# A change to a kernel

A Trainium2 kernel in raw Bass. Each change is traced through the code before it is run; then its result is given, and at the end why.

## The inputs

The reference program's inputs, by name, type and shape:

~~~text
x: float32 [32, 100, 256]
ctx_1024: float32 [32, 361, 256]
mask_BxS2_bk0: bool [32, 361]
L0_attn_WQ: float32 [16, 256, 64]
L0_attn_WK: float32 [16, 256, 64]
L0_attn_WV_down: float32 [16, 256, 64]
L0_attn_WV_up: float32 [16, 64, 256]
L0_xattn_q_w: float32 [256, 256]
L0_xattn_q_b: float32 [256]
L0_xattn_kv_w: float32 [256, 512]
L0_xattn_kv_b: float32 [512]
L0_xattn_proj_w: float32 [256, 256]
L0_xattn_proj_b: float32 [256]
L0_ffn_router_w: float32 [8, 256]
L0_ffn_gate_w: float32 [8, 704, 256]
L0_ffn_up_w: float32 [8, 704, 256]
L0_ffn_down_w: float32 [8, 256, 704]
~~~

## The kernel

This version passes the check below. Parts that the changes do not touch are left out, as marked.

~~~python
# ... lines 1 to 4 stand in the diff
F32R = mybir.dt.float32r
U8 = mybir.dt.uint8
U32 = mybir.dt.uint32
I32 = mybir.dt.int32
ALU = mybir.AluOpType
ACT = mybir.ActivationFunctionType
AX_X = mybir.AxisListType.X
B, S, E = 32, 100, 256
KE = E // 128
EPS = 1e-5
N1, D1 = 16, 64
C1 = N1 * D1 // 128
GB = 4
G1 = B // GB
GS = GB * S
# ... lines 20 to 23 left out
PR = 96
# ... lines 25 to 30 left out
X, FF = 8, 704
FC = -(-FF // 128)
QF = FF // 2
SLOTS = 128
NT = (B * S + X * (SLOTS - 1)) // SLOTS
CT = B * S // SLOTS
def wait(eng, sem, value):
    if isinstance(value, int) and value <= 0:
# ... lines 39 to 45 stand in the diff
        bank = [ctx.enter_context(nc.psum_tensor(f"a_bank{i}", [128, 512], F32)) for i in range(8)]
        q_ps, k_ps = bank[0], bank[1]
        score_ps = [bank[2], bank[3]]
        share_ps, v_ps = bank[4], bank[5]
# ... lines 50 to 77 stand in the diff
        exp_done, diag_ready, sums_ready, share_ready = (sem(n) for n in ("a_exp_done", "a_diag_ready", "a_sums_ready", "a_share_ready"))
        shareT_ready, shareT_evac, v_ready, v_scaled = (sem(n) for n in ("a_shareT_ready", "a_shareT_evac", "a_v_ready", "a_v_scaled"))
# ... lines 80 to 111 stand in the diff
                wait(sp, added, GB * g)
                sp.dma_start(x_nat[:, :, :], x_of[g]).then_inc(x_in, 16)
            def store(g):
# ... lines 115 to 135 stand in the diff
                    wait(pe, masked, 2 * n - 1 + i)
                    for b in (2 * i, 2 * i + 1):
                        last = pe.matmul(score_ps[i][0:S, 2 * S * (b % 2):2 * S * (b % 2) + 2 * S],
# ... lines 139 to 157 stand in the diff
                    last = pe.matmul(delta_ps[b // 2][0:S, E * (b % 2):E * (b % 2) + E], vT[:, c % 2, S * b:S * b + S],
# ... lines 159 to 171 stand in the diff
                    rows = slice(64 * h, 64 * h + 64)
                    last = act.activation(q_blk[rows, c % 2, :, h, :], q_ps[rows, 0:GS].rearrange("p (b s) -> p b s", b=GB),
                                          ACT.Copy, scale=D1 ** -0.5)
# ... lines 175 to 181 stand in the diff
                    act.wait_ge(max_ready, 2 * n + 1 + i)
                    for b in range(GB):
                        last = act.activation(probs[:, c % 2, i, b, :], scores[:, c % 2, i, b, :], ACT.Exp,
# ... lines 185 to 205 stand in the diff
            pool.memset(half[:, :], -0.5).then_inc(half_set, 1)
            pool.wait_ge(half_set, 1)
            pool.memset(q_blk[:, :, :, :, :], 0.0).then_inc(half_set, 1)
            pool.wait_ge(consts_in, 32)
# ... lines 210 to 216 stand in the diff
                    low = below[:, :].unsqueeze(1).to_broadcast([S, GB, S])
                    dve.scalar_tensor_tensor(out=dead[:, i], in0=sc, scalar=0.0, in1=low,
                                             op0=ALU.is_equal, op1=ALU.max).then_inc(dead_found, 1)
                wait(dve, exp_done, n - 1)
                for i in range(2):
                    dve.wait_ge(dead_found, 2 * n + 1 + i)
                    sc = score_ps[i][0:S, 0:GS].rearrange("s (b t) -> s b t", b=GB)
                    dve.scalar_tensor_tensor(out=scores[:, c % 2, i], in0=dead[:, i], scalar=BELOW, in1=sc,
                                             op0=ALU.mult, op1=ALU.add).then_inc(masked, 1)
                for i in range(2):
# ... lines 227 to 233 stand in the diff
                dve.reciprocal(inv[:, :, :], total[:, c % 2]).then_inc(sums_ready, 1)
                wait(dve, shareT_ready, n - 1)
                dve.wait_ge(sums_ready, 2 * n + 2)
# ... lines 237 to 253 stand in the diff
                                             op0=ALU.mult, op1=ALU.add).then_inc(added, 1)
                for b in range(GB):
                    dve.wait_ge(added, GB * g + b + 1)
                    dve.bn_stats(stats[:, b, :], y[:, b, :]).then_inc(stats_done, 1)
                dve.wait_ge(stats_done, 2 * GB * g + GB)
                dve.memset(pause[:, :], 0.0)
                for b in range(GB):
# ... lines 261 to 267 stand in the diff
                for b in range(GB):
# ... lines 269 to 277 stand in the diff
        SC = S2 + S2 % 2
        raw = lambda t: t.bitcast(F32)
        sb = lambda name, shape, dt=F32: ctx.enter_context(nc.sbuf_tensor(name, shape, dt))
        sem = lambda name: ctx.enter_context(nc.semaphore(name))
        bank = [ctx.enter_context(nc.psum_tensor(f"b_bank{i}", [128, 512], F32)) for i in range(8)]
        front_ps, stream_ps, exp_ps, o_ps, misc_ps = bank[0], bank[1:4], bank[4:6], bank[6], bank[7]
        ident = sb("b_ident", [128, 128])
        q_bias, k_bias = sb("b_q_bias", [PR, 3]), sb("b_k_bias", [PR, 3])
        v_bias = mem["v_bias"]
        wk_hi, wk_lo = (sb(f"b_wk_{n}", [128, KE, 3 * PR], F32R) for n in ("hi", "lo"))
        wv_hi, wv_lo = (sb(f"b_wv_{n}", [128, KE, E], F32R) for n in ("hi", "lo"))
# ... lines 289 to 296 left out
        c_hi, c_lo = (sb(f"b_c_{n}", [128, 2, KE, SC], F32R) for n in ("hi", "lo"))
        x1_T = mem["x1_T"]
        q_T = mem["q_T"]
        qT_hi, qT_lo = (sb(f"b_qT_{n}", [PR, 3, S], F32R) for n in ("hi", "lo"))
        q_hi, q_lo = (sb(f"b_q_{n}", [PR + 2, 2, N2 * S], F32R) for n in ("hi", "lo"))
        k_hi, k_lo = (sb(f"b_k_{n}", [PR + 2, 2, 3, SC], F32R) for n in ("hi", "lo"))
        v = mem["v"].rearrange("c a (i h d) -> c a i h d", i=3, h=N2)
        neg_max = sb("b_neg_max", [125, len(TILES)])
        max_hi, max_lo = (sb(f"b_max_{n}", [8, 2, 125], F32R) for n in ("hi", "lo"))
        probs = mem["probs"]
        o_raw, inv, o_T = (mem[n][:, 0, :] for n in ("o_raw", "inv", "o_T"))
        y = sb("b_y", [S, 2, E])
        pause = sb("b_pause", [1, 1])
        stats, mv = sb("b_stats", [S, 6]), sb("b_mv", [S, 2, 2])
        veps, rstd, half = sb("b_veps", [S, 1]), sb("b_rstd", [S, 1]), sb("b_half", [S, 1])
        x2_T = mem["x2_T"]
        best, value, first = sb("b_best", [S, 1]), sb("b_value", [S, X]), sb("b_first", [S, 1])
        zeros = mem["zeros"][:, 0, :]
        zeros_out = sem("b_zeros_out")
        consts_in, mask_read, mask_made, mask_out, ones_set = (sem(n) for n in (
            "b_consts_in", "b_mask_read", "b_mask_made", "b_mask_out", "b_ones_set"))
        x1_in, mask_in, max_in = ([sem(f"b_{n}{p}") for p in range(2)] for n in ("x1_in", "mask_in", "max_in"))
        ctx_in = sem("b_ctx_in")
        res_in, x2_out = sem("b_res_in"), [sem(f"b_x2_out{p}") for p in range(2)]
        x1T_ready, x1T_evac, q_ready, q_evac, q_split, blk_ready = (sem(n) for n in (
            "b_x1T_ready", "b_x1T_evac", "b_q_ready", "b_q_evac", "b_q_split", "b_blk_ready"))
        w_hi_made, w_split, c_hi_made, c_split, k_hi_made, max_hi_made = (sem(n) for n in (
            "b_w_hi_made", "b_w_split", "b_c_hi_made", "b_c_split", "b_k_hi_made", "b_max_hi_made"))
        k_ready, k_evac, v_ready, v_evac, score_ready, max_done = (sem(n) for n in (
            "b_k_ready", "b_k_evac", "b_v_ready", "b_v_evac", "b_score_ready", "b_max_done"))
        maxT_ready, maxT_evac, shifted_ready, exp_done = (sem(n) for n in (
            "b_maxT_ready", "b_maxT_evac", "b_shifted_ready", "b_exp_done"))
        o_ready, o_evac, sums_ready, inv_ready, o_normed, y_ready = (sem(n) for n in (
            "b_o_ready", "b_o_evac", "b_sums_ready", "b_inv_ready", "b_o_normed", "b_y_ready"))
        added, stats_done, var_ready, rstd_ready, x2_ready = (sem(n) for n in (
            "b_added", "b_stats_done", "b_var_ready", "b_rstd_ready", "b_x2_ready"))
        x2T_ready, x2T_evac, logits_ready, picked = (sem(n) for n in (
            "b_x2T_ready", "b_x2T_evac", "b_logits_ready", "b_picked"))
        def run(eng, position):
            for b in range(4):
                position(b, b % 2)
            with eng.Fori(2, B // 2 - 1) as pair:
                for p in range(2):
                    position(2 * pair + p, p)
            for b in range(B - 2, B + 2):
                position(b, b % 2)
        def live(b):
            return not isinstance(b, int) or 0 <= b < B
# ... lines 345 to 353 left out
        def _(sp):
            for dst, src in ((ident[:, :], io["ident"]), (q_bias[:, :], io["q_b"]), (k_bias[:, :], io["k_b"]),
# ... lines 356 to 358 left out
                sp.dma_start(dst, src).then_inc(consts_in, 16)
            sp.dma_start(mask_u8[:, :], io["mask"]).then_inc(mask_read, 16)
# ... lines 361 to 364 left out
            def load(b, p):
# ... lines 366 to 368 left out
                sp.dma_start(x1_nat[:, p, :], io["x1"][bass.ds(b * S, S), :]).then_inc(x1_in[p], 16)
                wait(sp, shifted_ready, 12 * (b - 1))
                for part in range(3):
                    sp.dma_start(raw(k_hi[MASK_ROW:MASK_ROW + 1, p, part, :]), io["mask_f"][bass.ds(b, 1), :]).then_inc(mask_in[p], 16)
            def load_context(b):
                if live(b):
                    wait(sp, c_split, b)
                    sp.dma_start(c_T, io["ctxT"][bass.ds(b, 1)].rearrange("a p k s -> (a p) k s")).then_inc(ctx_in, 16)
            def fetch(b):
                sp.dma_start(mem["gate_up"][:, bass.ds(b * FF, 2 * FF)], io["gate_up"][bass.ds(b * 64, 128), :])\
                  .then_inc(mem["gate_up_in"], 16)
            def position(b, p):
                if live(b) and p == 0 and not (isinstance(b, int) and b == 2 * (X * KE - 1)):
                    fetch(b)
                if live(b - 1):
                    wait(sp, added, b - 1)
                    sp.dma_start(x1_res[:, :], io["x1"][bass.ds((b - 1) * S, S), :]).then_inc(res_in, 16)
                if live(b - 2):
                    sp.wait_ge(x2_ready, b - 1)
                    sp.dma_start(io["x2"][bass.ds((b - 2) * S, S), :], y[:, p, :]).then_inc(x2_out[p], 16)
                load(b + 1, 1 - p)
                if live(b):
                    for i, (q, m) in enumerate(((q_hi, max_hi), (q_lo, max_lo))):
                        sp.wait_ge((max_hi_made, maxT_evac)[i], 2 * b + 2)
                        sp.dma_start(raw(q[MAX_ROW:MAX_ROW + 1, p, 0:1000]).rearrange("o (t w) -> o t w", t=8),
                                     raw(m[0:8, 0, 0:125])).then_inc(max_in[p], 16)
                        sp.dma_start(raw(q[MAX_ROW:MAX_ROW + 1, p, 1000:1600]).rearrange("o (t w) -> o t w", t=5),
                                     raw(m[0:5, 1, 0:120])).then_inc(max_in[p], 16)
# ... lines 397 to 404 left out
            for p in range(2):
                sp.wait_ge(x2_out[p], 16 * (B // 2))
        @block.gpsimd
        def _(pool):
            for n, (rows, value) in enumerate(ROWS):
                pool.memset(rows, value).then_inc(ones_set, 1)
                pool.wait_ge(ones_set, n + 1)
            pool.wait_ge(consts_in, 16 * 12)
            def position(b, p):
                if live(b):
                    wait(pool, shifted_ready, 12 * (b - 1))
                for i, (blk, q) in enumerate(((q_hi, qT_hi), (q_lo, qT_lo))):
                    if live(b):
                        pool.wait_ge(q_split, 2 * b + i + 1)
                        for part, (h0, n) in enumerate(PARTS):
                            cols = blk[0:PR, p, S * h0:S * (h0 + n)].rearrange("r (h s) -> r h s", h=n)
# ... lines 421 to 423 left out
                    if i == 0 and live(b - 2):
                        pool.wait_ge(var_ready, b - 1)
                        pool.tensor_tensor(rstd[:, :], veps[:, :], half[:, :], ALU.pow).then_inc(rstd_ready, 1)
            run(pool, position)
        @block.tensor
        def _(pe):
            pe.wait_ge(consts_in, 16 * 12)
            pe.wait_ge(ones_set, len(ROWS))
            pe.wait_ge(w_split, 2)
            def front(b, p):
                pe.wait_ge(x1_in[p], 8 * slot(b, p))
                wait(pe, q_evac, b)
# ... lines 436 to 440 left out
                for part in range(3):
# ... lines 442 to 445 left out
                    last.then_inc(k_ready, 1)
# ... lines 447 to 451 left out
                last.then_inc(q_ready, 1)
            def values(b, p):
                for i, (c0, n) in enumerate(CTX):
                    pe.wait_ge(k_evac, 3 * b + i + 1)
                    for j, (c, w) in enumerate(passes(c_hi, c_lo, wv_hi, wv_lo)):
                        for k in range(KE):
                            last = pe.matmul(stream_ps[i][0:n, 0:E], c[:, p, k, c0:c0 + n], w[:, k, :],
                                             start=(j == k == 0), stop=(j == 2 and k == KE - 1))
                    last.then_inc(v_ready, 1)
            def rows(b, p, t):
                part, col, w = TILES[t]
                if t == 0:
                    pe.wait_ge(k_evac, 3 * b + 3)
                    pe.wait_ge(mask_in[p], 24 * slot(b, p))
                pe.wait_ge(blk_ready, 6 * b + part + 1)
                if t < 3:
                    pe.wait_ge(v_evac, 3 * b + t + 1)
                else:
                    pe.wait_ge(max_done, 13 * b + t - 2)
                pe.matmul(stream_ps[t % 3][0:w, 0:SC], q_hi[0:MASK_ROW + 1, p, col:col + w],
                          k_hi[0:MASK_ROW + 1, p, part, :], start=True, stop=True).then_inc(score_ready, 1)
# ... lines 473 to 506 left out
            def project(b):
                pe.wait_ge(o_normed, b + 1)
                for quad in range(4):
                    last = pe.matmul(misc_ps[0:S, 0:E], o_T[:, S * quad:S * quad + S], wp[:, quad, :],
                                     start=(quad == 0), stop=(quad == 3))
                last.then_inc(y_ready, 1)
# ... lines 513 to 553 left out
        def _(act):
            def exps(b, r):
                part, col, w = RUNS[r]
                for j, (c0, n) in enumerate(CTX):
                    e = 3 * r + j
                    act.wait_ge(shifted_ready, 12 * b + e + 1)
                    act.activation(probs[0:n, j, col:col + w], exp_ps[e % 2][0:n, 0:w], ACT.Exp).then_inc(exp_done, 1)
# ... lines 561 to 605 left out
        def _(dve):
# ... lines 607 to 611 left out
            for i, (lo, hi, w) in enumerate(((wk_lo, wk_hi, mem["k_w"]), (wv_lo, wv_hi, mem["v_w"]))):
                dve.wait_ge(w_hi_made, i + 1)
                dve.tensor_tensor(lo[:, :, :], w, raw(hi[:, :, :]), ALU.subtract).then_inc(w_split, 1)
            def context_lo(b, p):
                if live(b):
                    dve.wait_ge(c_hi_made, b + 1)
                    wait(dve, v_ready, 3 * (b - 1))
                    dve.tensor_tensor(c_lo[:, p], c_T, raw(c_hi[:, p]), ALU.subtract).then_inc(c_split, 1)
            def keys_lo(b, p):
                wait(dve, shifted_ready, 12 * (b - 1))
                for part in range(3):
                    dve.wait_ge(k_hi_made, 3 * b + part + 1)
                    dve.scalar_tensor_tensor(out=k_lo[0:PR, p, part, :], in0=stream_ps[part][0:PR, 0:SC],
                                             scalar=k_bias[:, part:part + 1], in1=raw(k_hi[0:PR, p, part, :]),
                                             op0=ALU.add, op1=ALU.subtract).then_inc(k_evac, 1)
            def queries(b):
                dve.wait_ge(q_ready, b + 1)
                wait(dve, q_split, 2 * b)
                dve.tensor_tensor(q_T, front_ps[0:PR, 2 * S:5 * S].rearrange("r (t s) -> r t s", t=3),
                                  q_bias[:, :].unsqueeze(2).to_broadcast([PR, 3, S]), ALU.add).then_inc(q_evac, 1)
                dve.wait_ge(q_evac, b + 1)
# ... lines 633 to 635 left out
                dve.tensor_tensor(qT_lo[:, :, :], q_T, raw(qT_hi[:, :, :]), ALU.subtract).then_inc(q_split, 1)
            def maxima_lo(b, p):
# ... lines 638 to 640 left out
                dve.tensor_tensor(max_lo[0:5, 1, 0:120], o_ps[0:5, 128:248], raw(max_hi[0:5, 1, 0:120]),
                                  ALU.subtract).then_inc(maxT_evac, 1)
                dve.tensor_tensor(max_lo[0:8, 0, 0:125], o_ps[0:8, 0:125], raw(max_hi[0:8, 0, 0:125]),
                                  ALU.subtract).then_inc(maxT_evac, 1)
            def normalize(b, p):
                dve.wait_ge(rstd_ready, b + 1)
                dve.tensor_scalar(y[:, p, :], y[:, p, :], mv[:, p, 0:1], rstd[:, 0:1],
                                  ALU.subtract, ALU.mult).then_inc(x2_ready, 1)
            def pick(b):
                dve.wait_ge(logits_ready, b + 1)
                logits = misc_ps[0:S, 0:X]
                wait(dve, picked, 4 * b)
                dve.tensor_reduce(best[:, :], logits, AX_X, ALU.max).then_inc(picked, 1)
                dve.wait_ge(picked, 4 * b + 1)
                dve.scalar_tensor_tensor(out=value[:, :], in0=logits, scalar=best[:, 0:1], in1=rank[:, :],
                                         op0=ALU.is_equal, op1=ALU.add).then_inc(picked, 1)
                dve.wait_ge(picked, 4 * b + 2)
                dve.tensor_reduce(first[:, :], value[:, :], AX_X, ALU.max).then_inc(picked, 1)
                dve.wait_ge(picked, 4 * b + 3)
                dve.tensor_scalar(oh[:, bass.ds(b, 1), :], value[:, :].unsqueeze(1), first[:, 0:1], None,
                                  ALU.is_equal).then_inc(picked, 1)
            def biased(b, p):
                wait(dve, o_ready, b - 1)
                for i, (c0, n) in enumerate(CTX):
                    dve.wait_ge(v_ready, 3 * b + i + 1)
# ... lines 666 to 683 left out
            def add_up(b, p):
                dve.wait_ge(y_ready, b + 1)
                dve.wait_ge(res_in, 16 * (b + 1))
                wait(dve, x2T_ready, b - 1)
                if live(b - 2):
                    dve.wait_ge(x2_out[p], 8 * slot(b - 2, p))
                dve.tensor_tensor(y[:, p, :], misc_ps[0:S, 0:E], x1_res[:, :], ALU.add).then_inc(added, 1)
                dve.wait_ge(added, b + 1)
                dve.bn_stats(stats[:, :], y[:, p, :]).then_inc(stats_done, 1)
                dve.wait_ge(stats_done, 2 * b + 1)
                wait(dve, x2_ready, b - 1)
                dve.memset(pause[:, :], 0.0)
                dve.bn_aggr(mv[:, p, :], stats[:, :]).then_inc(stats_done, 1)
                dve.wait_ge(stats_done, 2 * b + 2)
                dve.tensor_scalar(veps[:, :], mv[:, p, 1:2], EPS, None, ALU.add).then_inc(var_ready, 1)
# ... lines 699 to 724 left out
def experts(nc, io, mem):
    gu, dn, oh, gu_in = mem["gate_up"], mem["down"], mem["choice"], mem["gate_up_in"]
    with ExitStack() as ctx:
        sb = lambda name, shape, dt=F32: ctx.enter_context(nc.sbuf_tensor(name, shape, dt))
        sem = lambda name: ctx.enter_context(nc.semaphore(name))
        bank = [ctx.enter_context(nc.psum_tensor(f"c_bank{i}", [128, 512], F32)) for i in range(8)]
# ... lines 731 to 755 left out
        veps, rstd, half = sb("c_veps", [SLOTS, 1]), sb("c_rstd", [SLOTS, 2]), sb("c_half", [SLOTS, 1])
        pause = sb("c_pause", [1, 1])
        consts_in, dn_in, half_set = (sem(n) for n in ("c_consts_in", "c_dn_in", "c_half_set"))
        x2_in = [sem(f"c_x2_in{i}") for i in range(4)]
        counted, math, slots_ready, experts_ready = (sem(n) for n in ("c_counted", "c_math", "c_slots_ready", "c_experts_ready"))
        numbered, scattered = sem("c_numbered"), sem("c_scattered")
        tile_in, out_out = [sem(f"c_tile_in{q}") for q in range(4)], [sem(f"c_out_out{p}") for p in range(2)]
        xT_ready, xT_evac, gate_ready, up_ready, silu_done, gated = (sem(n) for n in (
            "c_xT_ready", "c_xT_evac", "c_gate_ready", "c_up_ready", "c_silu_done", "c_gated"))
        hT_ready, hT_evac_a, hT_evac_b, y_ready = (sem(n) for n in (
            "c_hT_ready", "c_hT_evac_a", "c_hT_evac_b", "c_y_ready"))
        added, stats_done, var_ready, rstd_ready, out_ready = (sem(n) for n in (
            "c_added", "c_stats_done", "c_var_ready", "c_rstd_ready", "c_out_ready"))
        def run(eng, position):
            for j in range(4):
                position(j, j % 4)
            with eng.Fori(1, NT // 4 - 1) as four:
                for q in range(4):
                    position(4 * four + q, q)
            for j in range(NT - 4, NT + 2):
                position(j, j % 4)
        def live(j):
            return not isinstance(j, int) or 0 <= j < NT
        block = ctx.enter_context(nc.Block())
        @block.sync
        def _(sp):
            for dst, src in ((earlier[:, :], io["earlier"]), (ones[:, :], io["ones"]), (full[:, :], io["full"]),
                             (tile_no[:, :], io["tile_no"]), (ident[:, :], io["ident"])):
                sp.dma_start(dst, src).then_inc(consts_in, 16)
            sp.dma_start(number[:, :], io["number"]).then_inc(consts_in, 16)
# ... lines 786 to 789 left out
            sp.dma_start(gu_last, io["gate_up"][(X * KE - 1) * 128:, :]).then_inc(gu_in, 16)
            for x in range(X):
                sp.dma_start(dn[:, x], io["down"][x]).then_inc(dn_in, 16)
            def load(j, q):
                if live(j):
                    wait(sp, added, j - 3)
                    sp.dma_start(x_tile[:, q, :], io["sorted"][bass.ds(j * SLOTS, SLOTS), :]).then_inc(tile_in[q], 16)
            def position(j, q):
                load(j + 2, (q + 2) % 4)
            sp.wait_ge(scattered, 16 * B)
# ... lines 800 to 805 left out
        def _(pool):
            pool.memset(half[:, :], -0.5).then_inc(half_set, 1)
            pool.wait_ge(half_set, 1)
            pool.memset(h_T[FF - 128 * (FC - 1):, FC - 1, :], 0.0).then_inc(half_set, 1)
            pool.wait_ge(slots_ready, 1)
            pool.wait_ge(numbered, 1)
            for b in range(B):
                if b % (B // 4) == 0:
                    pool.wait_ge(x2_in[b // (B // 4)], 16)
                pool.indirect_dma_start(out=io["sorted"], out_offset=bass.IndirectOffsetOnAxis(ap=slot_of[:, b:b + 1], axis=0),
                                        in_=x2[:, b, :], in_offset=None).then_inc(scattered, 16)
            pool.wait_ge(half_set, 2)
            def position(j, q):
                p = q % 2
                if live(j - 1):
                    pool.wait_ge(var_ready, j)
                    if live(j - 3):
                        pool.wait_ge(out_ready, j - 2)
                    pool.tensor_tensor(rstd[:, 1 - p:2 - p], veps[:, :], half[:, :], ALU.pow).then_inc(rstd_ready, 1)
                if live(j - 2):
                    pool.wait_ge(out_ready, j - 1)
                    pool.indirect_dma_start(out=io["out"].rearrange("b s e -> (b s) e"),
                                            out_offset=bass.IndirectOffsetOnAxis(ap=token[:, p:p + 1], axis=0),
                                            in_=y[:, p, :], in_offset=None, bounds_check=B * S - 1,
                                            oob_is_err=False).then_inc(out_out[p], 16)
            run(pool, position)
        @block.tensor
        def _(pe):
            pe.wait_ge(consts_in, 16 * 6)
            flat = oh[:, :, :].rearrange("s b x -> s (b x)")
            pe.matmul(before_ps[0:S, 0:B * X], earlier[:, :], flat, start=True, stop=True).then_inc(counted, 1)
            pe.matmul(count_ps[0:S, 0:B * X], ones[:, :], flat, start=True, stop=True).then_inc(counted, 1)
            def expert(j):
                return pe.value_load(expert_of[0:1, bass.ds(j, 1)], min_val=0, max_val=X - 1)
# ... lines 840 to 845 left out
            def gate_up(j, p):
                x = expert(j)
                pe.wait_ge(xT_evac, j + 1)
                for h in range(2):
                    for ps, col, ready, freed in ((gate_ps, 0, gate_ready, silu_done), (up_ps, FF, up_ready, gated)):
                        wait(pe, freed, 2 * (j - 1) + h + 1)
                        for k in range(KE):
                            cols = slice(col + QF * h, col + QF * h + QF)
# ... lines 854 to 856 left out
                        last.then_inc(ready, 1)
# ... lines 858 to 866 left out
            def down(j, p):
# ... lines 868 to 888 left out
            pe.wait_ge(gu_in, 16 * X * KE)
# ... lines 890 to 892 left out
        def _(act):
            def turned_tile(j, p):
                act.wait_ge(xT_ready, j + 1)
                wait(act, up_ready, 2 * (j - 1))
                act.activation(x_T[:, p].rearrange("p k s -> p (k s)"), xT_ps[:, 0:KE * SLOTS], ACT.Copy).then_inc(xT_evac, 1)
            def position(j, q):
                p = q % 2
                if live(j - 1):
                    act.wait_ge(hT_ready, j)
                    wait(act, y_ready, j - 1)
                    act.activation(h_T[:, 4, :], hT_ps[1][:, 0:SLOTS], ACT.Copy).then_inc(hT_evac_b, 1)
                    act.activation(h_T[0:FF - 640, 5, :], hT_ps[1][0:FF - 640, SLOTS:2 * SLOTS], ACT.Copy).then_inc(hT_evac_b, 1)
# ... lines 905 to 914 left out
        def _(dve):
            steps = [0]
            def then(instruction):
                steps[0] += 1
                instruction.then_inc(math, 1)
                dve.wait_ge(math, steps[0])
# ... lines 921 to 928 left out
            dve.wait_ge(consts_in, 16 * 6)
# ... lines 930 to 954 left out
            def add_up(j, q):
                p = q % 2
                dve.wait_ge(y_ready, j + 1)
                if live(j - 2):
                    dve.wait_ge(out_out[p], 8 * (j - 2 - p + 2))
                dve.tensor_copy(token[:, p:p + 1], x_tile[:, q, E:E + 1])
                dve.tensor_tensor(y[:, p, :], y_ps[:, 0:E], x_tile[:, q, 0:E], ALU.add).then_inc(added, 1)
                dve.wait_ge(added, j + 1)
                wait(dve, stats_done, 2 * j)
                dve.bn_stats(stats[:, :], y[:, p, :]).then_inc(stats_done, 1)
                dve.wait_ge(stats_done, 2 * j + 1)
                dve.memset(pause[:, :], 0.0)
                dve.bn_aggr(mv[:, p, :], stats[:, :]).then_inc(stats_done, 1)
                dve.wait_ge(stats_done, 2 * j + 2)
                wait(dve, rstd_ready, j)
                dve.tensor_scalar(veps[:, :], mv[:, p, 1:2], EPS, None, ALU.add).then_inc(var_ready, 1)
            def normalize(j, p):
                dve.wait_ge(rstd_ready, j + 1)
                dve.tensor_scalar(y[:, p, :], y[:, p, :], mv[:, p, 0:1], rstd[:, p:p + 1],
                                  ALU.subtract, ALU.mult).then_inc(out_ready, 1)
# ... lines 975 to 992 left out
def decoder_layer(nc, io, phases="abc"):
    with ExitStack() as ctx:
        gu = ctx.enter_context(nc.sbuf_tensor("gate_up", [128, X, KE, 2 * FF], F32))
        dn = ctx.enter_context(nc.sbuf_tensor("down", [128, X, FC, E], F32))
        choice = ctx.enter_context(nc.sbuf_tensor("choice", [S, B, X], F32))
        gate_up_in = ctx.enter_context(nc.semaphore("gate_up_in"))
        for name, rows, cols in (("x1", B * S, E), ("x2", B * S, E), ("mask_f", B, S2 + S2 % 2),
                                 ("sorted", NT * SLOTS, E + 1)):
            if name not in io:
                io[name] = nc.dram_tensor(name, (rows, cols), F32).ap()
        def carve(space, parts):
            mem, at = {}, 0
            for name, (a, b) in parts.items():
# ... lines 1006 to 1018 stand in the diff
            last = rows_of(carve(gu_flat[:, (X * KE - 1) * 2 * FF:], {
                "x1_nat": (2, E), "x1_res": (1, E), "x1_T": (KE, S), "x2_T": (KE, S)}), {"x1_nat": S, "x1_res": S})
            cross_attention(nc, io, late | last | rows_of(carve(dn_flat, {
                "q_w": (KE, 3 * PR), "p_w": (4, E), "probs": (3, N2 * S), "v_bias": (1, E), "c_T": (KE, SC), "q_T": (3, S),
                "v": (2, 3 * N2 * 32), "o_raw": (1, 4 * S), "inv": (1, 4 * S), "o_T": (1, 4 * S), "zeros": (1, E + 1)}),
                {"probs": CTX[0][1], "v": CTX[0][1], "q_T": PR})
                            | {"choice": choice, "gate_up": gu_flat, "gate_up_in": gate_up_in})
        if "c" in phases:
            experts(nc, io, {"gate_up": gu, "down": dn, "choice": choice, "gate_up_in": gate_up_in})
def _constants(np):
# ... lines 1029 to 1036 left out
    return {
        "ident": np.eye(128, dtype=np.float32), "below": np.tril(ones, -1), "earlier": np.triu(ones, 1), "ones": ones,
        "block_of": block_of, "sum_of": sum_of, "rank": np.tile((X - np.arange(X, dtype=np.float32)) / (2 * X), (S, 1)),
        "full": np.tile(SLOTS * np.arange(CT, dtype=np.float32), (S, 1)), "tile_no": np.arange(NT, dtype=np.float32)[None],
        "number": np.arange(B * S, dtype=np.float32).reshape(B, S).T,
    }
def _arrays(np, a):
    rows = lambda w: w.reshape(-1, 128, w.shape[-1]).transpose(1, 0, 2)
    def parts(w):
        out = np.zeros((w.shape[0], len(PARTS) * PR), w.dtype)
        for i, (h0, n) in enumerate(PARTS):
            out[:, PR * i:PR * i + D2 * n] = w[:, D2 * h0:D2 * (h0 + n)]
        return out
    p_w = np.zeros((4, 32, 4, E), np.float32)
    p_w[:, 0:D2] = a["L0_xattn_proj_w"].reshape(4, 4, D2, E).transpose(1, 2, 0, 3)
    p_w[0, D2, 0] = a["L0_xattn_proj_b"]
    down = np.zeros((X, FC * 128, E), np.float32)
    down[:, 0:FF] = a["L0_ffn_down_w"].transpose(0, 2, 1)
# ... lines 1055 to 1061 stand in the diff
                       ((0, 0), (0, 0), (0, 0), (0, S2 % 2))),
        "mask": a["mask_BxS2_bk0"],
        "q_w": rows(parts(a["L0_xattn_q_w"])), "q_b": parts(a["L0_xattn_q_b"][None]).reshape(-1, PR).T,
        "k_w": rows(parts(a["L0_xattn_kv_w"][:, 0:E])), "k_b": parts(a["L0_xattn_kv_b"][None, 0:E]).reshape(-1, PR).T,
        "v_w": rows(a["L0_xattn_kv_w"][:, E:]), "v_b": a["L0_xattn_kv_b"][E:],
        "p_w": p_w.reshape(128, 4, E), "router": rows(a["L0_ffn_router_w"].T),
        "gate_up": gate_up.reshape(X * KE * 128, 2 * FF),
        "down": down.reshape(X, FC, 128, E).transpose(0, 2, 1, 3),
# ... lines 1070 to 1076 left out
    arrays, io = {}, {}
    for name, a in {**_arrays(_np, given), **_constants(_np)}.items():
        a = arrays[f"in_{name}"] = _np.ascontiguousarray(a)
        io[name] = nc.dram_tensor(f"in_{name}", a.shape, mybir.dt.from_np(a.dtype), kind="ExternalInput").ap()
# ... lines 1081 to 1084 left out
~~~

## The check

Each version is built for the chip and then run in the instruction-level simulator with its race detector on. The run must end, and the outputs must be finite and agree with the reference within bounds. A version can fail by a data race, a semaphore race, a deadlock, NaN or inf, wrong values, a read of memory that it has not written, or a refusal by the build. The simulator fills memory that was never written with NaN and refuses most reads of bytes that still belong to an earlier tile.

## Change 1, to the kernel above

~~~diff
--- before.py
+++ after.py
@@ -1,4 +1,5 @@
 from contextlib import ExitStack
+from math import prod
 import concourse.bass as bass
 from concourse import mybir
 F32 = mybir.dt.float32
@@ -39,7 +40,8 @@
         return
     eng.wait_ge(sem, value)
 def self_attention(nc, io, mem):
-    wq, wk, wv, wu, xT = mem["wq"], mem["wk"], mem["wv"], mem["wu"], mem["xT"]
+    take, take_more = mem["gate_up"], mem["down"]
+    raw = lambda t: t.bitcast(F32)
     with ExitStack() as ctx:
         sb = lambda name, shape, dt=F32: ctx.enter_context(nc.sbuf_tensor(name, shape, dt))
         sem = lambda name: ctx.enter_context(nc.semaphore(name))
@@ -50,28 +52,36 @@
         delta_ps = [bank[6], bank[7]]
         ident = sb("a_ident", [128, 128])
         below = sb("a_below", [S, S])
-        q_blk = sb("a_q_blk", [128, 2, GB, 2, S])
-        kT = sb("a_kT", [128, 2, GS])
-        dead = sb("a_dead", [S, 2, GB, S])
-        scores = sb("a_scores", [S, 2, 2, GB, S])
+        w = [take(128, KE, N1 * D1) for _ in range(3)]
+        w_hi, w_lo = ([sb(f"a_{n}_{half}", [128, KE, N1 * D1], F32R) for n in ("wq", "wk", "wv")] for half in ("hi", "lo"))
+        wu = take(128, C1, E)
+        x_raw = take(128, KE, GS)
+        x_hi, x_lo = (sb(f"a_x_{half}", [128, 2, KE, GS], F32R) for half in ("hi", "lo"))
+        q_blk = take(128, 2, GB, 2, S)
+        kT = take(128, 2, GS)
+        dead = take(S, 2, GB, S)
+        scores = take(S, 2, 2, GB, S)
         neg_max = sb("a_neg_max", [S, 2, 2, GB])
-        probs = sb("a_probs", [S, 2, 2, GB, S])
+        probs = take(S, 2, 2, GB, S)
         total = sb("a_total", [S, 2, 2, GB])
-        diag = sb("a_diag", [S, 2, 2, GB, S])
+        diag = take_more(S, 2, 2, GB, S)
         top = sb("a_top", [S, 2, GB])
         inv = sb("a_inv", [S, 2, GB])
-        share = sb("a_share", [S, 2, GB, 2 * D1])
-        shareT = sb("a_shareT", [128, 2, GS])
-        vT = sb("a_vT", [128, 2, GS])
-        x_nat = sb("a_x", [S, GB, E])
-        y = sb("a_y", [S, GB, E])
+        share = take_more(S, 2, GB, 2 * D1)
+        shareT = take_more(128, 2, GS)
+        vT = take_more(128, 2, GS)
+        x_nat = take_more(S, GB, E)
+        y = take_more(S, GB, E)
         stats = sb("a_stats", [S, GB, 6])
         pause = sb("a_pause", [1, 1])
         mv = sb("a_mv", [S, GB, 2])
         veps = sb("a_veps", [S, GB])
         rstd = sb("a_rstd", [S, GB])
         half = sb("a_half", [S, GB])
-        consts_in, qk_in, vu_in, x_in, x1_out = (sem(n) for n in ("a_consts_in", "a_qk_in", "a_vu_in", "a_x_in", "a_x1_out"))
+        consts_in, wu_in, x_in, x1_out = (sem(n) for n in ("a_consts_in", "a_wu_in", "a_x_in", "a_x1_out"))
+        w_in = [sem(f"a_{n}_in") for n in ("wq", "wk", "wv")]
+        w_hi_made, w_split, xT_in, x_hi_made, x_split = (sem(n) for n in (
+            "a_w_hi_made", "a_w_split", "a_xT_in", "a_x_hi_made", "a_x_split"))
         half_set = sem("a_half_set")
         q_ready, k_ready, q_evac, k_evac = (sem(n) for n in ("a_q_ready", "a_k_ready", "a_q_evac", "a_k_evac"))
         scores_ready, dead_found, masked, max_ready = (sem(n) for n in ("a_scores_ready", "a_dead_found", "a_masked", "a_max_ready"))
@@ -80,32 +90,36 @@
         delta_steps, added, stats_done, var_ready, rstd_ready, x1_ready = (
             sem(n) for n in ("a_delta_steps", "a_added", "a_stats_done", "a_var_ready", "a_rstd_ready", "a_x1_ready"))
         def schedule(stages):
-            def positions(g, cs, first=False, last=False):
-                for c in cs:
+            def positions(g, u, first=False, last=False):
+                for c in range(C1):
                     for lag, do in stages:
                         if lag <= c:
                             if not last:
-                                do(g, c - lag, C1 * g + c - lag)
+                                do(g, c - lag, C1 * g + c - lag, u)
                         elif lag <= c + C1 and not first:
-                            do(g - 1, c - lag + C1, C1 * g + c - lag)
+                            do(g - 1, c - lag + C1, C1 * g + c - lag, 1 - u)
             return positions
         def run(eng, stages):
             positions = schedule(stages)
-            positions(0, range(C1), first=True)
-            with eng.Fori(1, G1) as g:
-                positions(g, range(C1))
-            positions(G1, range(C1), last=True)
+            positions(0, 0, first=True)
+            positions(1, 1)
+            with eng.Fori(1, G1 // 2) as pair:
+                for u in range(2):
+                    positions(2 * pair + u, u)
+            positions(G1, 0, last=True)
         block = ctx.enter_context(nc.Block())
         @block.sync
         def _(sp):
-            sp.dma_start(xT[:, 0, :], io["xT"][0]).then_inc(qk_in, 16)
-            sp.dma_start(wq, io["wq"]).then_inc(qk_in, 16)
-            sp.dma_start(xT[:, 1, :], io["xT"][1]).then_inc(qk_in, 16)
-            sp.dma_start(wk, io["wk"]).then_inc(qk_in, 16)
+            def load_turned(g):
+                wait(sp, x_split, g)
+                sp.dma_start(x_raw, io["xT"][:, :, bass.ds(g * GS, GS)]).then_inc(xT_in, 16)
+            load_turned(0)
+            sp.dma_start(w[0], io["wq"]).then_inc(w_in[0], 16)
+            sp.dma_start(w[1], io["wk"]).then_inc(w_in[1], 16)
             sp.dma_start(below[:, :], io["below"]).then_inc(consts_in, 16)
             sp.dma_start(ident[:, :], io["ident"]).then_inc(consts_in, 16)
-            sp.dma_start(wv, io["wv"]).then_inc(vu_in, 16)
-            sp.dma_start(wu, io["wu"]).then_inc(vu_in, 16)
+            sp.dma_start(w[2], io["wv"]).then_inc(w_in[2], 16)
+            sp.dma_start(wu, io["wu"]).then_inc(wu_in, 16)
             x_of = io["x"].rearrange("(g b) s e -> g s b e", b=GB)
             x1_of = io["x1"].rearrange("(g b s) e -> g s b e", b=GB, s=S)
             def load(g):
@@ -115,21 +129,31 @@
                 sp.wait_ge(x1_ready, g + 1)
                 sp.dma_start(x1_of[g], y[:, :, :]).then_inc(x1_out, 16)
             load(0)
+            load_turned(1)
             with sp.Fori(1, G1) as g:
                 load(g)
+                load_turned(g + 1)
                 store(g - 1)
             store(G1 - 1)
-            sp.wait_ge(x1_out, 16 * G1 + 1)
+            sp.wait_ge(x1_out, 16 * G1)
         @block.tensor
         def _(pe):
-            def project_qk(g, c, n):
-                for w, ps, ready, evac in ((wq, q_ps, q_ready, q_evac), (wk, k_ps, k_ready, k_evac)):
+            def project(i, ps, c, u):
+                cols = slice(128 * c, 128 * c + 128)
+                for j, (half, x) in enumerate(((w_hi[i], x_hi), (w_lo[i], x_hi), (w_hi[i], x_lo))):
+                    for k in range(KE):
+                        last = pe.matmul(ps[:, 0:GS], half[:, k, cols], x[:, u, k, :],
+                                         start=(j == k == 0), stop=(j == 2 and k == KE - 1))
+                return last
+            def project_qk(g, c, n, u):
+                if c == 0:
+                    pe.wait_ge(x_split, g + 1)
+                for i, ps, ready, evac in ((0, q_ps, q_ready, q_evac), (1, k_ps, k_ready, k_evac)):
+                    if isinstance(n, int) and n == 0:
+                        pe.wait_ge(w_split, i + 1)
                     wait(pe, evac, n)
-                    for k in range(KE):
-                        last = pe.matmul(ps[:, 0:GS], w[:, k, 128 * c:128 * c + 128], xT[:, k, bass.ds(g * GS, GS)],
-                                         start=(k == 0), stop=(k == KE - 1))
-                    last.then_inc(ready, 1)
-            def score(g, c, n):
+                    project(i, ps, c, u).then_inc(ready, 1)
+            def score(g, c, n, u):
                 pe.wait_ge(q_evac, n + 1)
                 pe.wait_ge(k_evac, n + 1)
                 for i in range(2):
@@ -139,19 +163,20 @@
                                          kT[:, c % 2, S * b:S * b + S], q_blk[:, c % 2, b].rearrange("p h s -> p (h s)"),
                                          start=True, stop=True)
                     last.then_inc(scores_ready, 1)
-            def values(g, c, n):
+            def values(g, c, n, u):
                 pe.wait_ge(share_ready, n + 1)
                 wait(pe, shareT_evac, n)
                 for b in range(GB):
                     last = pe.transpose(share_ps[:, S * b:S * b + S], share[:, c % 2, b, :], ident[0:S, 0:S])
                 last.then_inc(shareT_ready, 1)
+                if isinstance(n, int) and n == 0:
+                    pe.wait_ge(w_split, 3)
                 wait(pe, v_scaled, n)
-                for k in range(KE):
-                    last = pe.matmul(v_ps[:, 0:GS], wv[:, k, 128 * c:128 * c + 128], xT[:, k, bass.ds(g * GS, GS)],
-                                     start=(k == 0), stop=(k == KE - 1))
-                last.then_inc(v_ready, 1)
-            def expand(g, c, n):
+                project(2, v_ps, c, u).then_inc(v_ready, 1)
+            def expand(g, c, n, u):
                 pe.wait_ge(v_scaled, n + 1)
+                if isinstance(n, int) and n == 0:
+                    pe.wait_ge(wu_in, 16)
                 if c == 0:
                     wait(pe, added, GB * g)
                 for b in range(GB):
@@ -159,13 +184,11 @@
                                      wu[:, c, :], start=(c == 0 and b % 2 == 0), stop=(c == C1 - 1),
                                      skip_group_check=True)
                 last.then_inc(delta_steps, 1)
-            pe.wait_ge(qk_in, 64)
             pe.wait_ge(consts_in, 32)
-            pe.wait_ge(vu_in, 32)
             run(pe, [(0, project_qk), (1, score), (4, values), (6, expand)])
         @block.scalar
         def _(act):
-            def evacuate(g, c, n):
+            def evacuate(g, c, n, u):
                 act.wait_ge(q_ready, n + 1)
                 wait(act, scores_ready, 2 * n - 2)
                 for h in range(2):
@@ -175,7 +198,7 @@
                 last.then_inc(q_evac, 1)
                 act.wait_ge(k_ready, n + 1)
                 act.activation(kT[:, c % 2, :], k_ps[:, 0:GS], ACT.Copy).then_inc(k_evac, 1)
-            def exps(g, c, n):
+            def exps(g, c, n, u):
                 wait(act, diag_ready, n - 1)
                 wait(act, share_ready, n - 1)
                 for i in range(2):
@@ -185,21 +208,32 @@
                                               bias=neg_max[:, c % 2, i, b:b + 1],
                                               accum_out=total[:, c % 2, i, b:b + 1])
                 last.then_inc(exp_done, 1)
-            def share_copy(g, c, n):
+            def share_copy(g, c, n, u):
                 act.wait_ge(shareT_ready, n + 1)
                 wait(act, v_scaled, n - 1)
                 act.activation(shareT[:, c % 2, :], share_ps[:, 0:GS], ACT.Copy, scale=1.0 / N1).then_inc(shareT_evac, 1)
+            def tokens_hi(g, u):
+                act.wait_ge(xT_in, 16 * g + 16)
+                wait(act, v_ready, C1 * (g - 1))
+                act.activation(x_hi[:, u], x_raw, ACT.Copy).then_inc(x_hi_made, 1)
+            def next_tokens_hi(g, c, n, u):
+                if c == 5:
+                    tokens_hi(g + 1, 1 - u)
+            tokens_hi(0, 0)
+            for i in range(3):
+                act.wait_ge(w_in[i], 16)
+                act.activation(w_hi[i][:, :, :], w[i], ACT.Copy).then_inc(w_hi_made, 1)
             act.wait_ge(half_set, 2)
-            run(act, [(0, evacuate), (2, exps), (4, share_copy)])
+            run(act, [(0, evacuate), (2, exps), (4, share_copy), (0, next_tokens_hi)])
         @block.gpsimd
         def _(pool):
-            def pick(g, c, n):
+            def pick(g, c, n, u):
                 pool.wait_ge(exp_done, n + 1)
                 wait(pool, sums_ready, n - 1)
                 eye = ident[0:S, 0:S].unsqueeze(1).to_broadcast([S, 2 * GB, S])
                 pool.tensor_tensor(diag[:, c % 2].rearrange("s i b t -> s (i b) t"),
                                    probs[:, c % 2].rearrange("s i b t -> s (i b) t"), eye, ALU.mult).then_inc(diag_ready, 1)
-            def inverse_root(g, c, n):
+            def inverse_root(g, c, n, u):
                 if c == C1 - 1:
                     pool.wait_ge(var_ready, g + 1)
                     pool.tensor_tensor(rstd[:, :], veps[:, :], half[:, :], ALU.pow).then_inc(rstd_ready, 1)
@@ -210,7 +244,7 @@
             run(pool, [(2, pick), (7, inverse_root)])
         @block.vector
         def _(dve):
-            def mask(g, c, n):
+            def mask(g, c, n, u):
                 for i in range(2):
                     dve.wait_ge(scores_ready, 2 * n + 1 + i)
                     sc = score_ps[i][0:S, 0:GS].rearrange("s (b t) -> s b t", b=GB)
@@ -227,7 +261,7 @@
                     dve.wait_ge(masked, 2 * n + 1 + i)
                     dve.tensor_reduce(neg_max[:, c % 2, i], scores[:, c % 2, i], AX_X, ALU.max,
                                       negate=True).then_inc(max_ready, 1)
-            def shares(g, c, n):
+            def shares(g, c, n, u):
                 dve.wait_ge(diag_ready, n + 1)
                 wait(dve, share_ready, n)
                 dve.tensor_reduce(top[:, :, :], diag[:, c % 2], AX_X, ALU.add).then_inc(sums_ready, 1)
@@ -237,17 +271,17 @@
                 wide = lambda t: t[:, :, :].rearrange("s i b -> s (i b)").unsqueeze(2).to_broadcast([S, 2 * GB, D1])
                 dve.tensor_tensor(share[:, c % 2].rearrange("s b (h d) -> s (b h) d", h=2), wide(top), wide(inv),
                                   ALU.mult).then_inc(share_ready, 1)
-            def scale_values(g, c, n):
+            def scale_values(g, c, n, u):
                 dve.wait_ge(shareT_evac, n + 1)
                 dve.wait_ge(v_ready, n + 1)
                 wait(dve, delta_steps, n - 1)
                 dve.tensor_tensor(vT[:, c % 2, :], v_ps[:, 0:GS], shareT[:, c % 2, :], ALU.mult).then_inc(v_scaled, 1)
-            def add_up(g, c, n):
+            def add_up(g, c, n, u):
                 if c < C1 - 1:
                     return
                 dve.wait_ge(delta_steps, C1 * g + C1)
                 dve.wait_ge(x_in, 16 * g + 16)
-                dve.wait_ge(x1_out, 16 * g + 1)
+                wait(dve, x1_out, 16 * g)
                 for b in range(GB):
                     dve.scalar_tensor_tensor(out=y[:, b, :], in0=x_nat[:, b, :], scalar=2.0,
                                              in1=delta_ps[b // 2][0:S, E * (b % 2):E * (b % 2) + E],
@@ -261,7 +295,7 @@
                     dve.bn_aggr(mv[:, b, :], stats[:, b, :]).then_inc(stats_done, 1)
                 dve.wait_ge(stats_done, 2 * GB * g + 2 * GB)
                 dve.tensor_scalar(veps[:, :], mv[:, :, 1], EPS, None, ALU.add).then_inc(var_ready, 1)
-            def normalize(g, c, n):
+            def normalize(g, c, n, u):
                 if c < C1 - 1:
                     return
                 dve.wait_ge(rstd_ready, g + 1)
@@ -269,9 +303,19 @@
                     last = dve.tensor_scalar(y[:, b, :], y[:, b, :], mv[:, b, 0:1], rstd[:, b:b + 1],
                                              ALU.subtract, ALU.mult)
                 last.then_inc(x1_ready, 1)
-            dve.memset(pause[:, :], 0.0).then_inc(x1_out, 1)
+            def tokens_lo(g, u):
+                dve.wait_ge(x_hi_made, g + 1)
+                wait(dve, v_ready, C1 * (g - 1))
+                dve.tensor_tensor(x_lo[:, u], x_raw, raw(x_hi[:, u]), ALU.subtract).then_inc(x_split, 1)
+            def next_tokens_lo(g, c, n, u):
+                if c == 5:
+                    tokens_lo(g + 1, 1 - u)
+            tokens_lo(0, 0)
+            for i in range(3):
+                dve.wait_ge(w_hi_made, i + 1)
+                dve.tensor_tensor(w_lo[i][:, :, :], w[i], raw(w_hi[i][:, :, :]), ALU.subtract).then_inc(w_split, 1)
             dve.wait_ge(consts_in, 32)
-            run(dve, [(5, scale_values), (1, mask), (3, shares), (7, add_up), (8, normalize)])
+            run(dve, [(0, next_tokens_lo), (5, scale_values), (1, mask), (3, shares), (7, add_up), (8, normalize)])
 def cross_attention(nc, io, mem):
     wq, wp, oh = mem["q_w"], mem["p_w"], mem["choice"]
     with ExitStack() as ctx:
@@ -1006,13 +1050,20 @@
                 mem[name] = space[:, at:at + a * b].rearrange("p (a b) -> p a b", a=a)
                 at += a * b
             return mem
+        def room(space):
+            used = [0]
+            def take(rows, *shape):
+                n, names = prod(shape), "abcdef"[:len(shape)]
+                view = space[0:rows, used[0]:used[0] + n]
+                used[0] += n
+                return view.rearrange(f"p ({' '.join(names)}) -> p {' '.join(names)}", **dict(zip(names, shape)))
+            return take
         def rows_of(mem, rows):
             return {name: view[0:rows.get(name, 128)] for name, view in mem.items()}
         gu_flat = gu[:, :, :, :].rearrange("p x k f -> p (x k f)")
         dn_flat = dn[:, :, :, :].rearrange("p x c e -> p (x c e)")
         if "a" in phases:
-            self_attention(nc, io, carve(gu_flat, {"wq": (KE, 1024), "wk": (KE, 1024), "wv": (KE, 1024),
-                                                   "wu": (C1, E), "xT": (KE, B * S)}))
+            self_attention(nc, io, {"gate_up": room(gu_flat), "down": room(dn_flat)})
         if "b" in phases:
             SC = S2 + S2 % 2
             late = carve(gu_flat[:, (X * KE - 2) * 2 * FF:], {"k_w": (KE, 3 * PR), "v_w": (KE, E)})
@@ -1055,7 +1106,7 @@
     gate_up = np.concatenate([a["L0_ffn_gate_w"], a["L0_ffn_up_w"]], axis=1).transpose(0, 2, 1)
     heads = lambda w: rows(w.transpose(1, 0, 2).reshape(E, N1 * D1))
     return {
-        "x": a["x"], "xT": a["x"].reshape(B * S, E).T.reshape(KE, 128, B * S),
+        "x": a["x"], "xT": np.pad(rows(a["x"].reshape(B * S, E).T), ((0, 0), (0, 0), (0, GS))),
         "wq": heads(a["L0_attn_WQ"]), "wk": heads(a["L0_attn_WK"]), "wv": heads(a["L0_attn_WV_down"]),
         "wu": rows(a["L0_attn_WV_up"].reshape(N1 * D1, E)),
         "ctxT": np.pad(a["ctx_1024"].transpose(0, 2, 1).reshape(B, KE, 128, S2).transpose(0, 2, 1, 3),
~~~

### Trace

1. Hunks in order.
 - Header: imports `prod`.
 - `self_attention` start: carved weights replaced by two takers; adds `raw`.
 - Buffers: `w`, `wu`, `x_raw`, `q_blk`, `kT`, `dead`, `scores`, `probs` come from the gate_up space, and `diag`, `share`, `shareT`, `vT`, `x_nat`, `y` from the down space. New F32R tensors are `w_hi/w_lo` (3 each) and `x_hi/x_lo`. Semaphores `qk_in`, `vu_in` go; `wu_in`, `w_in[3]`, `w_hi_made`, `w_split`, `xT_in`, `x_hi_made`, `x_split` come.
 - `schedule`/`run`: parity `u` is added, and the loop runs over pairs.
 - sync: `load_turned`, new weight loads, final `x1_out` wait 16*G1.
 - tensor: three-pass `project`, new waits in `project_qk`, `values`, `expand`.
 - scalar: `tokens_hi`, weight highs, stage `(0, next_tokens_hi)`.
 - gpsimd: signatures only.
 - vector: `tokens_lo`, weight lows, stage `(0, next_tokens_lo)` first; `x1_out` wait without the +1; the memset that gave the +1 is removed.
 - `decoder_layer`: `room`. `_arrays`: `xT` is now padded, partition first.

2. Space. gate_up holds 8*2*1408 = 22528 floats a partition; the takes are 6144 + 2048 + 800 + 1600 + 800 + 800 + 1600 + 1600 = 15392. down holds 8*6*256 = 12288; the takes are 1600 + 1024 + 800 + 800 + 1024 + 1024 = 6272. Both fit. SBUF: 90112 + 49152 + 1024 (choice), plus 6*8192 = 49152 for the weight halves, plus 2*6400 = 12800, plus about 1300 for small tensors, gives about 203540 bytes. The Trainium skill's SBUF page gives about 208 KiB usable (212992), so roughly 9 KiB remain.

3. Shapes. `rows(a["x"].reshape(B * S, E).T)` is (128, 2, 3200), padded to 3600 columns. `load_turned` goes up to group 8, columns 3200 to 3599, inside the array. `project` writes 400 columns of one bank, start only on j == k == 0 and stop on the last of six, so the group is one clean accumulation. Operands are F32R on both sides, written by ScalarE (`x_hi`, `w_hi`) and VectorE (`x_lo`, `w_lo`) as F32R outputs. All live in SBUF. These close.

4. Parity. `positions(0, 0)`, `positions(1, 1)`, then pairs 1..3 give g = 2..7 with u = 0, 1. `positions(8, 0, last=True)` calls with group 7 and `1 - u` = 1, which is group 7's half. `values(g, ...)` with lag 4 that spills into the next group also uses `1 - u`. Overwriting half u for group g waits `v_ready` >= 8*(g - 1), which is all projections of group g - 2, since values is the last reader. Closed.

5. `x1_out`. The old memset gave +1 and the waits carried +1; now `wait(dve, x1_out, 16 * g)` skips g = 0 and the end waits 128. Eight stores give 128. `store(g)` waits `x1_ready` g + 1, which follows the previous wait, so only one store is in flight. Consistent.

6. `x_raw` reuse. `load_turned(g)` waits `x_split` >= g; `tokens_lo(g - 1)` increments it after waiting `x_hi_made` >= g, so both readers of the old contents are finished. One `xT_in` DMA is in flight at a time. No race here.

7. Does startup advance? sync issues `load_turned(0)`, weights, constants, `load(0)`, then `load_turned(1)` on `x_split` >= 1. scalar runs `tokens_hi(0, 0)` on `xT_in` >= 16; vector runs `tokens_lo(0, 0)`; `x_split` becomes 1. The weight loops need only `w_in`. Group 0 starts, and `load_turned(1)` is issued. At c = 5 of `positions(0)`, `tokens_hi(1, 1)` waits `xT_in` >= 32, which that DMA supplies; its `v_ready` value is 0 and is skipped. `tokens_lo(1, 1)` makes `x_split` 2. Fine.

8. Does group 1 advance? At c = 5 of `positions(1)`, scalar calls `tokens_hi(2, 0)`: `act.wait_ge(xT_in, 16 * g + 16)` is 48, so it needs `load_turned(2)`. Sync issues that in the first trip of
 `with sp.Fori(1, G1) as g: load(g); load_turned(g + 1); store(g - 1)`,
 after `load(1)`. `load(1)` begins with `wait(sp, added, GB * g)`, so `added` >= 4. The sync stream cannot get past that wait to `load_turned(2)`.

9. When does `added` reach 4? Only `add_up` increments it, four per group, and `add_up` returns unless its own c is 7. It has lag 7: in `positions(0)` it runs only `add_up(0, 0)` at c = 7; in `positions(1)`, step c calls `do(g - 1, c - 7 + 8)`, so its own c is 7 at step c = 6. The four increments for group 0 therefore stand on the vector queue at step 6 of `positions(1)`.

10. What precedes step 6 on vector? Step 5 of `positions(1)` calls `next_tokens_lo(1, 5, ...)`, first in the stage list, hence `tokens_lo(2, 0)`: `dve.wait_ge(x_hi_made, g + 1)` is 3. The third `x_hi_made` comes from `tokens_hi(2, 0)` of step 8. The ring is:
 - vector at step 5 waits `x_hi_made` 3;
 - scalar waits `xT_in` 48;
 - sync waits `added` 4 before it can issue that DMA;
 - `added` 4 comes from vector at step 6.

11. Could another increment break it? `xT_in` is raised only by `load_turned`: calls 0 and 1 stand before the loop, giving 32. `x_hi_made` is raised only in `tokens_hi`; the weight loop raises `w_hi_made`. The wait in `load(1)` takes a register expression in the loop, so `wait` does not skip it, and its value is 4. Each wait sits in its engine's own instruction stream, so nothing later on that engine is reached. Other engines only stall behind these.

12. Remaining places, briefly. `wu_in`, `w_split` and `w_in` counts match their increments (16; 3 in order; 16 each). `q_blk` is still zeroed by gpsimd before scalar writes, with `half_set` >= 2. The end of the kernel would have consumed group 8's load, as `tokens_hi(8, 0)` waits `xT_in` 144. No fault comes earlier than the ring.

13. Weighing: the ring of steps 8 to 10 is certain on every schedule, in group 1, before any output of the first phase is stored. Nothing printed suggests a build refusal, and the race checks closed. The forecast is a hang: sync in `load(1)`, scalar in `tokens_hi(2)`, and vector in `tokens_lo(2)`, each waiting on another of the three.

Verdict before the run: it deadlocks (chance of passing: 3 in 100).

### Result

The version deadlocked.

~~~text
DeadlockException: Deadlock detected!
simulate(): machine quiescent with 40 timeline(s) still parked — deadlock:
  core 0 I-1781: parked on SemWait { wait: SyncWait { sync_type: semaphore, id: 110, ant_name: Some("a_xT_in"), wait_mode: sem_ge_imm, wait_value: Some(48), wait_reg: None }, receive_overhead_ns: 4 }
  core 0 I-2457: parked on SemWait { wait: SyncWait { sync_type: semaphore, id: 122, ant_name: Some("a_exp_done"), wait_mode: sem_ge_imm, wait_value: Some(13), wait_reg: None }, receive_overhead_ns: 8 }
  core 0 I-2840: parked on SemWait { wait: SyncWait { sync_type: semaphore, id: 111, ant_name: Some("a_x_hi_made"), wait_mode: sem_ge_imm, wait_value: Some(3), wait_reg: None }, receive_overhead_ns: 11 }
  core 0 I-558: parked on SemWait { wait: SyncWait { sync_type: semaphore, id: 129, ant_name: Some("a_v_scaled"), wait_mode: sem_ge_imm, wait_value: Some(9), wait_reg: None }, receive_overhead_ns: 29 }
~~~

## Trying a fix

Steps 8 to 10 of the trace found this. I-1781 on `a_xT_in` 48 and I-2840 on `a_x_hi_made` 3 are two sides of that ring; `a_exp_done` 13 and `a_v_scaled` 9 are stalls behind it. The repair can issue `load_turned(2)` before `added` 4 is required.

~~~diff
--- before.py
+++ after.py
@@ -132,6 +132,6 @@
             load_turned(1)
             with sp.Fori(1, G1) as g:
+                load_turned(g + 1)
                 load(g)
-                load_turned(g + 1)
                 store(g - 1)
             store(G1 - 1)
~~~

Trip g now first waits `x_split` >= g + 1, made at step 5 of `positions(g - 1)`; the preceding `store(g - 2)` needs only step 7 there. Thus the tile arrives for step 5 of `positions(g)`, and `load(g)` and `store(g - 1)` follow from steps 6 and 7. `x_raw` keeps its guard, and counts and space stay the same. The remaining risk is a fault in later groups or the unverified accuracy of the three-pass products, which the hang hid. Chance of passing: 87 in 100.

The patched version passed the check.

The run confirms the swap: all groups ran and the three-pass products stayed within the bounds; the patched version was not run on a chip. The patch cures the fault and adds no wait. It gives up no overlap that the code shows, because `added` >= 4 * g comes later on VectorE's stream than `x_split` >= g + 1. Issuing `load_turned` from another queue would also part the two waits, but no run tested that.

## Why change 1 failed

Each engine's stream stops at its first unmet wait, and a DMA that stands behind that wait is not issued; the code shows this order on the sync queue. Before the change the same wait in `load(g)` was harmless, because all of `xT` was fetched ahead of the loop. The Trainium skill's page on hangs names an unsatisfiable set of waits as a cause, so a chip would hang too (not run).

The trace in hindsight. The forecast was right. Steps 8 to 10 decided it: the `xT_in` and `x_hi_made` values that they derived are the printed ones, and the third edge, on sync, is fixed by the code. Recounting agrees with the space sum of about 203540 bytes. The failing run stopped in group 1, so it did not exercise the later-group parity of step 4 or the final waits of step 5; the patched version ran through both and passed.

To carry over. When a prefetch is added to an in-order DMA queue, check every wait ahead of it on that queue: if the awaited increment can come only after some engine has passed a wait that needs the prefetch, directly or through another engine, the queues lock.
